# A change to a kernel

A Trainium2 kernel in raw Bass. Each change is traced through the code before it is run; then its result is given, and at the end why.

## The inputs

From the reference program:

~~~python
kernel_name = 'mk_perceiver_d2_seqx_r4_c3dc92'
~~~

The reference program's inputs, by name, type and shape:

~~~text
x: float32 [1, 128, 512]
ctx_2048: float32 [1, 12544, 512]
itok_BxS_0_1023: int32 [1, 128]
L0_xattn_W_kvc: float32 [512, 128]
L0_xattn_W_dq: float32 [512, 192]
L0_xattn_W_uq: float32 [192, 2048]
L0_xattn_W_qr: float32 [192, 1024]
L0_xattn_W_uk: float32 [128, 2048]
L0_xattn_W_kr: float32 [128, 64]
L0_xattn_W_uv: float32 [128, 2048]
L0_xattn_W_o: float32 [2048, 512]
L0_attn_proj_w: float32 [512, 512]
L0_attn_proj_b: float32 [512]
L0_attn_qkv_w: float32 [1536, 512]
L0_attn_qkv_b: float32 [1536]
L0_attn_attn_out_w: float32 [512, 512]
L0_attn_attn_out_b: float32 [512]
L0_attn_ln_g: float32 [512]
L0_attn_ln_b: float32 [512]
L0_attn_in_proj_w: float32 [2048, 512]
L0_attn_conv_w: float32 [1024, 4]
L0_attn_conv_b: float32 [1024]
L0_attn_x_proj_w: float32 [160, 1024]
L0_attn_dt_proj_w: float32 [1024, 128]
L0_attn_dt_proj_b: float32 [1024]
L0_attn_A_log: float32 [1024, 16]
L0_attn_D: float32 [1024]
L0_attn_out_proj_w: float32 [512, 1024]
L0_ffn_w1: float32 [1408, 512]
L0_ffn_w2: float32 [1408, 512]
L0_ffn_w3: float32 [512, 1408]
L1_xattn_wq: float32 [512, 512]
L1_xattn_bq: float32 [512]
L1_xattn_wkv: float32 [1024, 512]
L1_xattn_bkv: float32 [1024]
L1_xattn_wp: float32 [512, 512]
L1_xattn_bp: float32 [512]
L1_attn_wq_a: float32 [512, 384]
L1_attn_q_a_ln_w: float32 [384]
L1_attn_wq_b: float32 [384, 3072]
L1_attn_wkv_a: float32 [512, 192]
L1_attn_kv_a_ln_w: float32 [128]
L1_attn_wkv_b: float32 [128, 4096]
L1_attn_wo: float32 [2048, 512]
L1_ffn_router_w: float32 [32, 512]
L1_ffn_e_bias: float32 [32]
L1_ffn_W_gate: float32 [32, 512, 256]
L1_ffn_W_up: float32 [32, 512, 256]
L1_ffn_W_down: float32 [32, 256, 512]
L1_ffn_shared_gate: float32 [512, 512]
L1_ffn_shared_up: float32 [512, 512]
L1_ffn_shared_down: float32 [512, 512]
~~~

## The kernel

This version passes the check below. Parts that the changes do not touch are left out, as marked.

~~~python
from contextlib import ExitStack
import numpy as np
import concourse.bass as bass
from concourse import mybir
ALU = mybir.AluOpType
ACT = mybir.ActivationFunctionType
F32 = mybir.dt.float32
I32 = mybir.dt.int32
U32 = mybir.dt.uint32
F32R = mybir.dt.float32r
BF16 = mybir.dt.bfloat16
F16 = mybir.dt.float16
AX = mybir.AxisListType.X
P = 128
D = 512
KC = D // P
H = 16
LK = 12544
WIN = 9
TB = 8
NB = P // TB
WK = WIN * TB
FF = 1408
FM = FF // P
DI = 1024
DC = DI // P
# ... lines 27 to 41 stand in the diff
             kb=36736, s=42496, pT=32128, ocT=34176, ohT=38784)
L0A_W = dict(proj=21888, qkv=23936, ao=30080, inp=32128, xp=40320, dt=41600, out=42624, rows=46720)
L0A_T = dict(hT=16896, qkT=17408, v=18432, p=18944, pT=19968, cT=20992, ao=16896,
             u=17408, sz=18456, uc=19480, dl=20504, ud=21528, Bb=22552, Cb=24600, dA=26648,
# ... lines 46 to 54 stand in the diff
MOE_W = dict(ring=25344, router=41344, sg=41472, su=43520, sd=45568, eb=47616)
MOE_T = dict(msk=12288, big=13376, sm=15424, eg=16000, hh=16512, hT=17024, sgt=17536)
BIG = 48768
SLOT = 3072
SLOTS = 4
# ... lines 60 to 62 left out
        self.sem, self.names, self.n = sem, names, 0
        self.at = {name: i + 1 for i, name in enumerate(names)}
        assert len(self.at) == len(names)
    def done(self, name):
        assert self.names[self.n] == name, (self.names[self.n], name)
        self.n += 1
        return self.sem, 1
    def __getitem__(self, name):
        return self.sem, self.at[name]
PE_STEPS = [
# ... lines 73 to 79 stand in the diff
    "qn0 qa0 g1 g3 g5 g7 kb P0 PT0 oc oh0",
    "P1 wr0 z2 cs2 wr1 wr2 y_exp2 eA2 Bb2 Cb2 wt0 wt1 dA0 dA1 dA2 dA3 dA4 dA5 dA6 dA7 wt2",
    "e3",
    "wqT4",
    "qn5 kn5 v5 P5a P5b PT5 o5",
    "rt6 sg6"]
DVE_STEPS = [
    "idx xn0 xT0 qc0 qn0 qr0 qa0 g0 g2 g4 g6 g8 kc kr krT kb sub0 P0 PT0 oc oh0 x1",
# ... lines 88 to 94 stand in the diff
def build(nc, A, out):
    with ExitStack() as st:
        def sb(name, shape, dt=F32):
            return st.enter_context(nc.sbuf_tensor(name, shape, dt))
        def sem(name):
            return st.enter_context(nc.semaphore(name))
        big = sb("big", [P, BIG])
        base = nc.sbuf_base - 4 * BIG
# ... lines 103 to 116 stand in the diff
        cst = sb("cst", [P, 721])
        ones = sb("ones", [P, P])
        cols = sb("cols", [P, 204])
        sc = sb("sc", [P, 128])
# ... lines 121 to 126 left out
        pk = st.enter_context(nc.psum_tensor("pk", [P, 8, 512], F32))
        ident = cst[:, 0:128]
        ropeT = cst[:, 128:256]
        before = cst[:, 256:384]
        causal = cst[:, 384:512]
        ropet = cst[:, 512:640]
        same = cst[:, 640:712]
        jrow = cst[:, 712:721]
        def R(off, *shape, rows=P):
            n = 1
            for s in shape:
                n *= s
            v = big[0:rows, off:off + n]
            if len(shape) == 1:
                return v
            names = "abcd"[:len(shape)]
# ... lines 143 to 151 stand in the diff
        pool_s = Steps(sem("pool_steps"), POOL_STEPS)
# ... lines 153 to 157 left out
        gathered = sem("gathered")
# ... lines 159 to 186 stand in the diff
        hT_done = sem("expert_h_turned")
        hTc_done = sem("expert_hT_copied")
        dn_done = sem("expert_down_done")
        L = loads
        block = st.enter_context(nc.Block())
        @block.sync
        def _(sp):
            def load(dst, name, group):
                sp.dma_start(dst, A[name]).then_inc(L[group], 16)
            load(xres[:, :], "x", "x")
            load(cst[:, :], "cst", "cst")
            sp.dma_start(seg_i[:, 0:1], A["seg"].rearrange("a t -> t a")).then_inc(L["seg"], 16)
            sp.dma_start(seg_i[:, 1:1 + P], A["seg"].broadcast_to([P, P])).then_inc(L["seg"], 16)
# ... lines 200 to 213 left out
            sp.wait_ge(*dve_s["x1"])
            sp.dma_start(R(w["rows"], 4 * D), A["rows0"].broadcast_to([P, 4 * D])).then_inc(L["rows0"], 16)
# ... lines 216 to 222 left out
            sp.wait_ge(*dve_s["x2"])
            w = L1X_W
            load(R(w["wq"], 2048), "wq", "l1x_w")
# ... lines 226 to 248 stand in the diff
            load(R(w["kbv"], 2048), "kbv", "l1a_k")
            load(R(w["wo"], 8192), "wo5", "l1a_o")
            w = MOE_W
            load(R(w["router"], 128), "router", "shared")
# ... lines 253 to 255 left out
            sp.dma_start(R(w["eb"], NE), A["ebias"].broadcast_to([P, NE])).then_inc(L["shared"], 16)
            sp.wait_ge(*pe_s["qp5"])
            GU = 2 * 2 * P * KC
            moe = A["moe"]
            for s in range(SLOTS):
                sp.dma_start(R(MOE_W["ring"] + s * SLOT, GU), moe[s, :, 0:GU]).then_inc(L[f"gate_up{s}"], 16)
                sp.dma_start(R(MOE_W["ring"] + s * SLOT + GU, SLOT - GU), moe[s, :, GU:SLOT]).then_inc(L[f"down{s}"], 16)
            sp.wait_ge(*dve_s["x5"])
            sp.dma_start(R(MOE_T["msk"], 1088), A["moec"].broadcast_to([P, 1088])).then_inc(L["shared"], 16)
            with sp.Fori(1, NE // SLOTS) as i:
                for s in range(SLOTS):
                    weights = moe[bass.ds(i * SLOTS + s, 1)].rearrange("a p n -> (a p) n")
# ... lines 268 to 275 left out
        def _(pool):
# ... lines 277 to 297 left out
            for c in range(DC):
# ... lines 299 to 304 left out
                nc.gpsimd.tensor_tensor(R(t["dB"] + (c % 2) * 2048, NS, P),
                                        ud[:, c, :].unsqueeze(1).broadcast_to([P, NS, P]), Bb,
# ... lines 307 to 354 stand in the diff
        @block.tensor
        def _(pe):
            mm = nc.tensor.matmul
            def turn(dst, src, n=P):
                return nc.tensor.transpose(dst, src, ident[0:n, 0:n])
            def turn_x(k, bank, src=xn, name=None):
                pe.wait_ge(*dve_s[f"xn{k}"])
                for c in range(KC):
                    m = turn(pk[:, bank, c * P:(c + 1) * P], src[:, c * P:(c + 1) * P])
                m.then_inc(*pe_s.done(f"xT{k}"))
            def project_T(bank, w, x, cols_, kcs, m0=0):
                for m_ in range(cols_):
                    for c in range(kcs):
                        m = mm(pk[:, bank + m_ // 4, (m_ % 4) * P:(m_ % 4 + 1) * P],
                               w[:, c, (m0 + m_) * P:(m0 + m_ + 1) * P], x[:, c, :],
                               start=(c == 0), stop=(c == kcs - 1))
                return m
            def project(bank, w, x, n, kcs, n0=0, start=True, stop=True):
                for c in range(kcs):
                    m = mm(pk[:, bank, 0:n], x[:, c, :], w[:, c, n0:n0 + n],
                           start=(start and c == 0), stop=(stop and c == kcs - 1),
                           skip_group_check=not (start and stop))
                return m
# ... lines 378 to 497 left out
            pr = R(t["p"], 8, P)
# ... lines 499 to 502 left out
            pT = R(t["pT"], 8, P)
# ... lines 504 to 555 left out
            project_T(0, R(w["w1"], KC, FF), xT, FM, KC).then_inc(*pe_s.done("x13"))
            project_T(3, R(w["w2"], KC, FF), xT, FM, KC).then_inc(*pe_s.done("x23"))
            pe.wait_ge(*dve_s["h3"])
            pe.wait_ge(*act_s["wt2"])
            project(6, R(w["w3"], FM, D), R(t["h"], FM, P), D, FM).then_inc(*pe_s.done("y3"))
            w, t = L1X_W, L1X_T
            pe.wait_ge(*dve_s["wq4"])
            wq, wp = R(w["wq"], KC, D), R(w["wp"], KC, D)
            for c in range(KC):
                for m_ in range(KC):
                    m = turn(pk[:, c, m_ * P:(m_ + 1) * P], wq[:, m_, c * P:(c + 1) * P])
            m.then_inc(*pe_s.done("wqT4"))
            pe.wait_ge(*dve_s["x3"])
            for c in range(KC):
# ... lines 570 to 696 stand in the diff
            pe.wait_ge(L["l1a_q"], 64)
            project(1, R(w["qa"], KC, 384), xT, 384, KC).then_inc(*pe_s.done("ql5"))
            project(2, R(w["kva"], KC, 256), xT, 256, KC).then_inc(*pe_s.done("ckv5"))
            pe.wait_ge(*dve_s["ql5"])
            ql = R(t["ql"], 3, P)
# ... lines 702 to 706 left out
            turn(pk[:, 4, P:2 * P], R(t["kpe"], P)).then_inc(*pe_s.done("kT5"))
            pe.wait_ge(*dve_s["kT5"])
            qlT = R(t["qlT"], 3, P)
            project_T(0, R(w["qbn"], 3, 2048), qlT, H, 3).then_inc(*pe_s.done("qn5"))
# ... lines 711 to 728 left out
            pr = R(t["p"], H, P)
# ... lines 730 to 736 left out
            v, pT = R(t["v"], H, P), R(t["kn"], H, P)
# ... lines 738 to 757 left out
            def turn_h(e, s):
                hh = R(t["hh"] + (s % 2) * 256, 2, P)
# ... lines 760 to 799 left out
        def _(act):
            def copy(dst, src):
                return nc.scalar.activation(dst, src, ACT.Copy)
# ... lines 803 to 832 left out
            def ternary_round(k, n):
                wk = R(FFN_W[n], 5632)
                nc.scalar.activation(wk, wk, ACT.Identity, scale=sc[:, 112 + k:113 + k],
                                     bias=sc[:, 116:117]).then_inc(*act_s.done(f"wr{k}"))
# ... lines 837 to 862 left out
            for c in range(DC):
# ... lines 864 to 868 left out
                for s in range(NS):
                    m = nc.scalar.activation(dA[:, s, :], dl[:, c, :], ACT.Exp,
                                             scale=cols[:, 76 + c * NS + s:77 + c * NS + s])
# ... lines 872 to 875 left out
            nc.scalar.activation(e[:, 0:1024], pk[:, 0:2, :], ACT.Sigmoid)
# ... lines 877 to 958 stand in the diff
            two("v5", t["v"], 4).then_inc(*act_s.done("v5"))
            for k, half in enumerate("ab"):
                act.wait_ge(*dve_s["sub5" + half])
                p5 = R(t["p"] + 1024 * k, 1024)
                nc.scalar.activation(p5, p5, ACT.Exp, scale=float(192.0 ** -0.5)).then_inc(*act_s.done("P5" + half))
# ... lines 964 to 992 left out
        def _(dve):
            V = nc.vector
            n_chain = [0]
            def link(ins):
                n_chain[0] += 1
                ins.then_inc(dve_chain, 1)
                dve.wait_ge(dve_chain, n_chain[0])
            def step(ins, name):
                ins.then_inc(*dve_s.done(name))
                dve.wait_ge(*dve_s[name])
# ... lines 1003 to 1016 left out
            def bc(ap, *shape):
                return ap.broadcast_to(list(shape))
# ... lines 1019 to 1122 left out
            step(V.tensor_copy(R(t["pT"], 2, 512), pk[:, 0:2, :]), "PT1")
# ... lines 1124 to 1229 left out
            wq, wp = R(L1X_W["wq"], KC, D), R(L1X_W["wp"], KC, D)
# ... lines 1231 to 1238 left out
            dve.wait_ge(L["l1x_kv"], 32)
# ... lines 1240 to 1362 stand in the diff
            link(V.bn_aggr(sc[:, 8:10], bn[:, :]))
# ... lines 1364 to 1367 left out
            dve.wait_ge(L["l1a_k"], 48)
            ql, ckv = R(t["ql"], 384), R(t["ckv"], 256)
# ... lines 1370 to 1381 left out
            step(V.scalar_tensor_tensor(out=ql, in0=ql, scalar=rstd[:, 6:7], in1=R(t["rows"], 384), op0=ALU.mult, op1=ALU.mult), "ql5")
            link(V.scalar_tensor_tensor(out=ckv[:, 0:P], in0=ckv[:, 0:P], scalar=rstd[:, 7:8], in1=R(t["rows"] + 384, P), op0=ALU.mult, op1=ALU.mult))
# ... lines 1384 to 1493 left out
def kernel(**inputs):
    import concourse.bacc as bacc
    from concourse.bass_utils import run_bass_kernel_spmd as run
    I = {k: np.asarray(v) for k, v in inputs.items()}
# ... lines 1498 to 1506 left out
    same = (np.arange(P)[:, None] % TB == np.arange(WK)[None, :] % TB)
# ... lines 1508 to 1546 left out
    kb = I[p + "wkv_b"].reshape(P, H, 2 * P)
# ... lines 1548 to 1564 left out
    A = {k: nc.dram_tensor("in_" + k, v.shape, mybir.dt.from_np(v.dtype), kind="ExternalInput").ap() for k, v in a.items()}
# ... lines 1566 to 1569 left out
~~~

## The check

Each version is built for the chip and then run in the instruction-level simulator with its race detector on. The run must end, and the outputs must be finite and agree with the reference within bounds. A version can fail by a data race, a semaphore race, a deadlock, NaN or inf, wrong values, a read of memory that it has not written, or a refusal by the build. The simulator fills memory that was never written with NaN and refuses most reads of bytes that still belong to an earlier tile.

## Change 1, to the kernel above

~~~diff
--- before.py
+++ after.py
@@ -27,15 +27,13 @@
 NS = 16
 NE = 32
 CAP = 5
-TA, TBB = 4, 3
-STEP = (TA + TBB) * P
-STEPS = LK // STEP
-VW = 97
-VL = 65
+KB = 512
+BLOCKS = (LK + KB - 1) // KB
+KEYS = [min(KB, LK - b * KB) for b in range(BLOCKS)]
+TILES = [n // P for n in KEYS]
+NT = LK // P
 MAGIC = 12582912.0
 NEG = 1.0e30
-SPLITS = [[], [0, 1], [2, 3], [], [0], [1, 2], [3], []]
-SHIFT = 15
 L0X_W = dict(dq=0, uq=768, qr=4864, uk=8960, kr=11008, kvc=11136, uv=11648, wo=13696)
 L0X_T = dict(g=32128, gT=36736, g2=41344, qn=42496, qr=44544, qa=46592,
              kcT=768, kcb=8320, kr=1920, krT=3072, krm=4864, vm=6016, vneg=7168,
@@ -46,9 +44,10 @@
              dB=32128, h=36224, hc=38272)
 FFN_W = dict(w1=0, w2=5632, w3=11264)
 FFN_T = dict(t=16896, e=16896, h=18304)
-L1X_W = dict(raw_kv=33536, wq=42752, wp=44800, rows=46848, ctx=40704)
-L1X_T = dict(v=11264, vf=16696, p=17720, pT=21816, o=22840, m=24392, qf=11264, ql=11776)
-L1X_R = dict(k=0, qs=7168, qh=12288, wh=25344, wl=29440, chA=33536, clA=35584, chB=37632, clB=39168)
+L1X_W = dict(raw_kv=33536, wq=42752, wp=44800, rows=46848, raw=(19712, 21760))
+L1X_T = dict(wqT=8192, k=(0, 2048), v=(4096, 6144), kb=(8192, 10240), vb=(12288, 14336), p=(16384, 18432),
+             oT=20480, rec=20992, qT=23808, mx=41728)
+L1X_R = dict(wh=25344, wl=29440, ch=(33536, 35584), cl=(37632, 39680), mrow=24320, ones=24832, mh=24960)
 L1A_W = dict(qa=25344, qbn=26880, qbp=33024, kva=39168, kbk=0, kbv=2048, wo=4096)
 L1A_T = dict(ql=12288, qlT=12672, ckv=13056, kT=13312, kpe=13568, p=13696, qn=15744, qp=17792,
              kn=19840, v=21888, rows=23936)
@@ -73,7 +72,7 @@
     "xT0 q_latent0 q_nope0 q_rope0 q_abs0 g0 g1 g2 g3 g4 g5 g6 g7 g8 kc kr krT kb S0 PT0 oc oh0 y0",
     "xT1 h1 qk1 v1 S1 PT1 c1 ao1 xT2 u2 gam2 z2 dt2 bc2 dl2 B2 C2 ys0 ys1 ys2 ys3 ys4 ys5 ys6 ys7 y2",
     "xT3 x13 x23 y3",
-    "wqT4 wpT4 xT4 q4 oT4 y4",
+    "wqT4 wpT4 xT4 q4 m4 oq4 oT4 y4",
     "xT5 ql5 ckv5 qlT5 kT5 qn5 qp5 kn5 S5 v5 PT5 o5 y5",
     "xT6 rt6 sg6 su6 sd6 pos6"]
 ACT_STEPS = [
@@ -88,7 +87,7 @@
     "xn1 xT1 h1 qk1 v1 sub1 P1 PT1 c1 ao1 xn2 xT2 wsum2 gam2 u2 conv2 wc0 dtbc2 wc1 dlin2 sp2 delta2 ud2 Bb2 Cb2 "
     "hc0 hc1 hc2 hc3 hc4 hc5 hc6 hc7 y2s y2 wc2 x2",
     "xn3 xT3 wq4 h3 kv4 x3",
-    "wqT4 wpT4 xn4 xT4 q4 o4 oT4 x4",
+    "wqT4 wpT4 xn4 xT4 q4 xm4 m4 on4 o4 oT4 x4",
     "xn5 xT5 ql5 kpe5 kT5 qn5 qp5 kn5 sub5a sub5b v5 P5a P5b PT5 o5 x5",
     "xn6 xT6 sel6 sg6 x6"]
 POOL_STEPS = ["dB0 dB1 dB2 dB3 dB4 dB5 dB6 dB7"]
@@ -103,14 +102,13 @@
         def half_tensor(name, off, *shape):
             return nc.alloc_sbuf_tensor_at(name, [P, *shape], F32R, offset=base + 4 * off)
         r = L1X_R
-        k_stack = [half_tensor("k_stack_a", r["k"], 4, 2, TA * P),
-                   half_tensor("k_stack_b", r["k"] + 8 * TA * P, 4, 2, TBB * P)]
-        q_stack = half_tensor("q_stack", r["qs"], H, 2, P)
-        q_h = half_tensor("q_h", r["qh"], 4, P)
         wkv_h = half_tensor("wkv_h", r["wh"], KC, 2 * D)
         wkv_l = half_tensor("wkv_l", r["wl"], KC, 2 * D)
-        ctx_h = [half_tensor("ctx_h_a", r["chA"], KC, TA * P), half_tensor("ctx_h_b", r["chB"], KC, TBB * P)]
-        ctx_l = [half_tensor("ctx_l_a", r["clA"], KC, TA * P), half_tensor("ctx_l_b", r["clB"], KC, TBB * P)]
+        ctx_h = [half_tensor("ctx_h_a", r["ch"][0], KC, KB), half_tensor("ctx_h_b", r["ch"][1], KC, KB)]
+        ctx_l = [half_tensor("ctx_l_a", r["cl"][0], KC, KB), half_tensor("ctx_l_b", r["cl"][1], KC, KB)]
+        neg_max_rows = half_tensor("neg_max_rows", r["mrow"], 512)
+        ones_r = half_tensor("ones_r", r["ones"], P)
+        neg_max_h = half_tensor("neg_max_h", r["mh"], H)
         xres = sb("xres", [P, D])
         xn = sb("xn", [P, D])
         xT = sb("xT", [P, KC, P])
@@ -143,9 +141,16 @@
             return v.rearrange(f"p ({' '.join(names)}) -> p {' '.join(names)}",
                                **dict(zip(names, shape)))
         rows0 = R(L0A_W["rows"], 4 * D)
-        vs_parts = [R(L1X_T["v"], TA * H * VW // 2).bitcast(BF16).rearrange("p (a b c) -> p a b c", a=TA, b=H),
-                    R(L1X_T["v"] + TA * H * VW // 2, TBB * H * VW // 2).bitcast(BF16).rearrange("p (a b c) -> p a b c", a=TBB, b=H)]
-        pT_parts = R(L1X_T["pT"], 1024).bitcast(F16).rearrange("p (a b c d) -> p a b c d", a=2, b=2, c=4)
+        ctx_raw = [R(o, KC, KB) for o in L1X_W["raw"]]
+        k_new = [R(o, 4, KB) for o in L1X_T["k"]]
+        v_new = [R(o, 4, D) for o in L1X_T["v"]]
+        k_old = [R(o, 4, KB) for o in L1X_T["kb"]]
+        v_old = [R(o, 4, D) for o in L1X_T["vb"]]
+        p_T = [R(o, 4, 512) for o in L1X_T["p"]]
+        qT = R(L1X_T["qT"], 4, P)
+        peak = R(L1X_T["mx"], BLOCKS, H)
+        k_spill = nc.dram_tensor("k_spill", (BLOCKS, P, 4, KB), F32).ap()
+        v_spill = nc.dram_tensor("v_spill", (BLOCKS, P, 4, D), F32).ap()
         pe_s = Steps(sem("pe_steps"), PE_STEPS)
         act_s = Steps(sem("act_steps"), ACT_STEPS)
         dve_s = Steps(sem("dve_steps"), DVE_STEPS)
@@ -159,28 +164,33 @@
         gathered2 = sem("gathered2")
         loads = {n: sem("ld_" + n) for n in (
             "x cst seg l0x_a l0x_b l0x_c l0x_d l0x_o cols rows0 l0a_a l0a_b l0a_c l0a_d w1 w2 w3 l1x_w l1x_kv "
-            "ctx l1a_q l1a_k l1a_o shared gate_up0 gate_up1 gate_up2 gate_up3 down0 down1 down2 down3").split()}
+            "ctx0 ctx1 l1a_q l1a_k l1a_o shared gate_up0 gate_up1 gate_up2 gate_up3 down0 down1 down2 down3").split()}
         stored = sem("stored")
-        s_done = sem("scores_done")
-        k_done = sem("k_projected")
-        k_copied = sem("k_copied")
-        k_upper = sem("k_upper_written")
-        v_done = sem("v_projected")
-        v_copied = sem("values_copied")
-        v_split = sem("v_split")
         ctx_upper = sem("ctx_upper_written")
         ctx_split = sem("ctx_split")
-        pool_chain = sem("pool_chain")
+        proj_done = sem("keys_values_projected")
+        proj_copied = sem("keys_values_copied")
+        k_spilled = [sem("keys_spilled_even"), sem("keys_spilled_odd")]
+        v_spilled = [sem("values_spilled_even"), sem("values_spilled_odd")]
+        s_done = sem("scores_done")
+        max_done = sem("block_max_done")
+        k_back = [sem("keys_loaded_even"), sem("keys_loaded_odd")]
+        v_back = [sem("values_loaded_even"), sem("values_loaded_odd")]
+        st_done = sem("turned_scores_done")
         exp_done = sem("weights_done")
-        negm_done = sem("max_done")
-        corr_done = sem("correction_done")
-        t_done = sem("weights_turned")
-        t_upper = sem("turned_upper_written")
-        t_copied = sem("turned_split")
         pv_done = sem("values_summed")
-        o_scaled = sem("sum_scaled")
-        o_done = sem("sum_taken")
-        loop_chain = sem("loop_chain")
+        first_q = [8 * b for b in range(BLOCKS)]
+        PROJECTED = first_q[-1] + 4 + TILES[-1]
+        def quanta(b):
+            order = []
+            for g in range(4):
+                order.append(("k", g))
+                if g < TILES[b]:
+                    order.append(("v", g))
+            return order
+        def copied_after(b, what, g):
+            return first_q[b] + quanta(b).index((what, g)) + 1
+        first_t = [4 * b for b in range(BLOCKS)]
         gu_done = sem("gate_up_done")
         eg_done = sem("expert_exp_done")
         h_done = sem("expert_h_done")
@@ -226,23 +236,43 @@
             load(R(w["wp"], 2048), "wp", "l1x_w")
             load(R(w["raw_kv"], 4096), "wkv", "l1x_kv")
             sp.dma_start(R(w["rows"], 1024), A["rows4"].broadcast_to([P, 1024])).then_inc(L["l1x_kv"], 16)
-            raw = R(w["ctx"], KC, TA * P)
-            def ctx_tile(start, tiles):
-                sp.dma_start(raw[:, :, 0:tiles * P], A["ctxT"][:, :, bass.ds(start, tiles * P)]).then_inc(L["ctx"], 16)
-            ctx_tile(0, TA)
-            sp.wait_ge(ctx_split, 4)
-            ctx_tile(TA * P, TBB)
-            with sp.Fori(1, STEPS) as i:
-                sp.wait_ge(ctx_split, i * 8)
-                ctx_tile(i * STEP, TA)
-                sp.wait_ge(ctx_split, i * 8 + 4)
-                ctx_tile(i * STEP + TA * P, TBB)
-            sp.wait_ge(k_done, 8 * (STEPS - 1) + 8)
+            def ctx_block(b):
+                sp.dma_start(ctx_raw[b % 2][:, :, 0:KEYS[b]], A["ctxT"][:, :, b * KB:b * KB + KEYS[b]]).then_inc(L[f"ctx{b % 2}"], 16)
+            def spill(b):
+                n, nt = KEYS[b], TILES[b]
+                sp.wait_ge(proj_copied, copied_after(b, "k", 3))
+                sp.dma_start(k_spill[b, :, :, 0:n], k_new[b % 2][:, :, 0:n]).then_inc(k_spilled[b % 2], 16)
+                sp.wait_ge(proj_copied, copied_after(b, "v", nt - 1))
+                sp.dma_start(v_spill[b, :, 0:nt, :], v_new[b % 2][:, 0:nt, :]).then_inc(v_spilled[b % 2], 16)
+            def fetch(b):
+                n, nt = KEYS[b], TILES[b]
+                if b < 2:
+                    sp.wait_ge(*dve_s["q4"])
+                else:
+                    sp.wait_ge(st_done, first_t[b - 1])
+                sp.wait_ge(k_spilled[b % 2], 16 * (b // 2 + 1))
+                sp.dma_start(k_old[b % 2][:, :, 0:n], k_spill[b, :, :, 0:n]).then_inc(k_back[b % 2], 16)
+                if b >= 2:
+                    sp.wait_ge(pv_done, first_t[b - 1])
+                sp.wait_ge(v_spilled[b % 2], 16 * (b // 2 + 1))
+                sp.dma_start(v_old[b % 2][:, 0:nt, :], v_spill[b, :, 0:nt, :]).then_inc(v_back[b % 2], 16)
+            ctx_block(0)
+            ctx_block(1)
+            for b in range(BLOCKS):
+                if b + 2 < BLOCKS:
+                    sp.wait_ge(ctx_split, b + 1)
+                    ctx_block(b + 2)
+                spill(b)
+            fetch(0)
+            fetch(1)
+            sp.wait_ge(proj_done, PROJECTED)
             w = L1A_W
             load(R(w["qa"], 1536), "qa5", "l1a_q")
             load(R(w["kva"], 1024), "kva", "l1a_q")
             load(R(w["qbn"], 6144), "qbn", "l1a_q")
             load(R(w["qbp"], 6144), "qbp", "l1a_q")
+            for b in range(2, BLOCKS):
+                fetch(b)
             sp.wait_ge(*dve_s["x4"])
             sp.dma_start(R(L1A_T["rows"], D), A["rows5"].broadcast_to([P, D])).then_inc(L["l1a_k"], 16)
             load(R(w["kbk"], 2048), "kbk", "l1a_k")
@@ -307,48 +337,11 @@
                                         ALU.mult).then_inc(*pool_s.done(f"dB{c}"))
             inverse_root(3, 3)
             inverse_root(4, 4)
-            raw = R(L1X_W["ctx"], KC, TA * P)
-            tiles = (TA, TBB)
-            vf = R(L1X_T["vf"], 2, 512)
-            def ctx_lower(half, c, before_):
-                n = tiles[half] * P
-                pool.wait_ge(ctx_upper, before_ + 1)
-                nc.gpsimd.tensor_tensor(ctx_l[half][:, c, :], raw[:, c, 0:n], ctx_h[half][:, c, :].bitcast(F32),
-                                        ALU.subtract).then_inc(ctx_split, 1)
-            def v_parts(half, kt, buf, before_):
-                one = ones[:, 0:32].unsqueeze(1).broadcast_to([P, H, 32])
-                v3 = vs_parts[half][:, kt, :, :]
-                x = vf[:, buf, :].rearrange("p (h d) -> p h d", h=H)
-                pool.wait_ge(v_copied, before_ + 1)
-                nc.gpsimd.tensor_tensor(v3[:, :, 0:32], x, one, ALU.mult).then_inc(pool_chain, 1)
-                pool.wait_ge(pool_chain, before_ * 3 + 1)
-                nc.gpsimd.tensor_tensor(x, x, v3[:, :, 0:32], ALU.subtract).then_inc(pool_chain, 1)
-                pool.wait_ge(pool_chain, before_ * 3 + 2)
-                nc.gpsimd.tensor_tensor(v3[:, :, 33:65], x, one, ALU.mult).then_inc(pool_chain, 1)
-                pool.wait_ge(pool_chain, before_ * 3 + 3)
-                nc.gpsimd.tensor_tensor(v3[:, :, 65:97], x, v3[:, :, 33:65], ALU.subtract).then_inc(v_split, 1)
-            for c in range(KC):
-                ctx_lower(0, c, c)
-            for c in range(KC):
-                ctx_lower(1, c, 4 + c)
-            pool.wait_ge(*dve_s["q4"])
-            for g in range(4):
-                v_parts(0, g, g % 2, g)
-            def unit(u, i, last=False):
-                half, g = u // 4, u % 4
-                nxt = 1 - half
-                if not last:
-                    for c in SPLITS[u]:
-                        ctx_lower(half, c, i * 8 + (8 + 4 * half + c))
-                if not (last and half == 1) and g < tiles[nxt]:
-                    v_parts(nxt, g, u % 2, i * 7 + (4 + u if u < 4 else 3 + u))
-            unit(0, 0)
-            with pool.Fori(0, STEPS - 1) as i:
-                for u in range(1, 8):
-                    unit(u, i)
-                unit(0, i + 1)
-            for u in range(1, 8):
-                unit(u, STEPS - 1, last=True)
+            for b in range(BLOCKS):
+                n = KEYS[b]
+                pool.wait_ge(ctx_upper, b + 1)
+                nc.gpsimd.tensor_tensor(ctx_l[b % 2][:, :, 0:n], ctx_raw[b % 2][:, :, 0:n],
+                                        ctx_h[b % 2][:, :, 0:n].bitcast(F32), ALU.subtract).then_inc(ctx_split, 1)
             inverse_root(5, 5)
             inverse_root(6, 6, 2)
             inverse_root(7, 8)
@@ -570,127 +563,109 @@
                 for m_ in range(KC):
                     m = turn(pk[:, 4 + c, m_ * P:(m_ + 1) * P], wp[:, m_, c * P:(c + 1) * P])
             m.then_inc(*pe_s.done("wpT4"))
+            def project_keys(b, g):
+                n = KEYS[b]
+                i = copied_after(b, "k", g) - 1
+                if i >= 4:
+                    pe.wait_ge(proj_copied, i - 3)
+                gs = slice(g * P, (g + 1) * P)
+                for c in range(KC):
+                    for j, (a, x) in enumerate(((wkv_h, ctx_h), (wkv_l, ctx_h), (wkv_h, ctx_l))):
+                        m = mm(pk[:, 4 + i % 4, 0:n], a[:, c, gs], x[b % 2][:, c, 0:n],
+                               start=(c == 0 and j == 0), stop=(c == KC - 1 and j == 2))
+                m.then_inc(proj_done, 1)
+            def project_values(b, kt):
+                i = copied_after(b, "v", kt) - 1
+                if i >= 4:
+                    pe.wait_ge(proj_copied, i - 3)
+                ks = slice(kt * P, (kt + 1) * P)
+                for c in range(KC):
+                    for j, (x, a) in enumerate(((ctx_h, wkv_h), (ctx_h, wkv_l), (ctx_l, wkv_h))):
+                        m = mm(pk[:, 4 + i % 4, :], x[b % 2][:, c, ks], a[:, c, D:2 * D],
+                               start=(c == 0 and j == 0), stop=(c == KC - 1 and j == 2))
+                m.then_inc(proj_done, 1)
+            def scores(b, g):
+                n = KEYS[b]
+                pe.wait_ge(proj_copied, copied_after(b, "k", g))
+                if 4 * b + g:
+                    pe.wait_ge(max_done, 4 * b + g)
+                for j in range(4):
+                    r = slice(32 * j, 32 * j + 32)
+                    m = mm(pk[:, j, 0:n], qT[r, g, :], k_new[b % 2][r, g, 0:n], start=True, stop=True)
+                m.then_inc(s_done, 1)
+            def turned_scores(T):
+                b, kt = T // 4, T % 4
+                if kt == 0:
+                    pe.wait_ge(k_back[b % 2], 16 * (b // 2 + 1))
+                if T >= 2:
+                    pe.wait_ge(exp_done, 2 * T - 1)
+                for j in range(4):
+                    r = slice(32 * j, 32 * j + 32)
+                    mm(pk[:, (4 * T + j) % 6, :], ones_r[r, :], neg_max_rows[r, :], start=True, stop=False,
+                       skip_group_check=True)
+                for g in range(4):
+                    for j in range(4):
+                        r = slice(32 * j, 32 * j + 32)
+                        m = mm(pk[:, (4 * T + j) % 6, g * P:(g + 1) * P], k_old[b % 2][r, g, kt * P:(kt + 1) * P],
+                               qT[r, g, :], start=False, stop=(g == 3), skip_group_check=True)
+                m.then_inc(st_done, 1)
+            def weigh(T):
+                b, kt = T // 4, T % 4
+                if kt == 0:
+                    pe.wait_ge(v_back[b % 2], 16 * (b // 2 + 1))
+                pe.wait_ge(exp_done, 2 * T + 2)
+                for g in range(4):
+                    for j in range(4):
+                        h = 4 * g + j
+                        mm(pk[32 * j:32 * j + 32, 6, g * P:(g + 1) * P], v_old[b % 2][:, kt, 32 * h:32 * h + 32],
+                           p_T[T % 2][:, j, g * P:(g + 1) * P], start=(T == 0 and g == 0), stop=(T == NT - 1),
+                           skip_group_check=True)
+                for j in range(4):
+                    m = mm(pk[32 * j:32 * j + 32, 7, :], ones[:, 0:32], p_T[T % 2][:, j, :], start=(T == 0),
+                           stop=(T == NT - 1), skip_group_check=True)
+                m.then_inc(pv_done, 1)
+            def quantum(b, what, g):
+                (project_keys if what == "k" else project_values)(b, g)
             pe.wait_ge(*dve_s["wqT4"])
             pe.wait_ge(*act_s["wqT4"])
+            pe.wait_ge(*dve_s["wpT4"])
+            pe.wait_ge(*dve_s["kv4"])
+            pe.wait_ge(ctx_split, 1)
+            for what, g in quanta(0):
+                quantum(0, what, g)
             turn_x(4, 0)
             pe.wait_ge(*dve_s["xT4"])
-            pe.wait_ge(*dve_s["wpT4"])
-            project_T(1, R(t["p"], KC, D), xT, 4, KC).then_inc(*pe_s.done("q4"))
-            pr = (R(t["p"], 4, 512), R(t["p"] + 2048, 4, 512))
-            tiles = (TA, TBB)
-            def k_part(half, g, chunks=range(KC), bank=4):
-                n = tiles[half] * P
-                gs = slice(g * P, (g + 1) * P)
-                for c in chunks:
-                    for j, (a, b) in enumerate(((wkv_h, ctx_h), (wkv_l, ctx_h), (wkv_h, ctx_l))):
-                        m = mm(pk[:, bank, 0:n], a[:, c, gs], b[half][:, c, :],
-                               start=(c == 0 and j == 0), stop=(c == KC - 1 and j == 2))
-                if c == KC - 1:
-                    m.then_inc(k_done, 1)
-            def v_part(half, kt, bank=4):
-                ks = slice(kt * P, (kt + 1) * P)
-                for c in range(KC):
-                    for j, (a, b) in enumerate(((ctx_h, wkv_h), (ctx_h, wkv_l), (ctx_l, wkv_h))):
-                        m = mm(pk[:, bank, :], a[half][:, c, ks], b[:, c, D:2 * D],
-                               start=(c == 0 and j == 0), stop=(c == KC - 1 and j == 2))
-                m.then_inc(v_done, 1)
-            pe.wait_ge(ctx_split, 4)
+            project_T(1, R(t["wqT"], KC, D), xT, 4, KC).then_inc(*pe_s.done("q4"))
+            pe.wait_ge(*dve_s["q4"])
+            for b in range(1, BLOCKS):
+                pe.wait_ge(ctx_split, b + 1)
+                for what, g in quanta(b):
+                    quantum(b, what, g)
+                    if what == "k":
+                        scores(b - 1, g)
             for g in range(4):
-                k_part(0, g, bank=4 + g)
-            pe.wait_ge(*dve_s["q4"])
-            for kt in range(4):
-                v_part(0, kt, bank=kt)
-            def next_keys(u, i, chunks):
-                if u == 0:
-                    pe.wait_ge(ctx_split, i * 8 + 8)
-                if u == 4:
-                    pe.wait_ge(ctx_split, i * 8 + 12)
-                pe.wait_ge(v_copied, i * 7 + (4 + u if u < 4 else 3 + u))
-                pe.wait_ge(k_copied, i * 8 + (u + 4))
-                k_part(1 - u // 4, u % 4, chunks)
-            def unit(u, i, first=False, last=False, prev=None):
-                n_ = i * 8 + u
-                half, g = u // 4, u % 4
-                nt = tiles[half]
-                turn_w, weigh, pt = values(*(prev or (u, i)))
-                nxt = 1 - half
-                project_next = not (last and half == 1)
-                if project_next and u != 4:
-                    next_keys(u, i, (0, 1))
-                if not first:
-                    pe.wait_ge(exp_done, n_)
-                    turn_w(0)
-                    turn_w(1)
-                if project_next and u != 4:
-                    k_part(nxt, g, (2, 3))
-                if last and u == 4:
-                    pe.wait_ge(k_copied, n_ + 4)
-                for hh in range(4):
-                    for j in range(2):
-                        m = mm(pk[:, hh, 0:nt * P], q_stack[:, 4 * g + hh, j, :], k_stack[half][:, g, hh // 2, :],
-                               start=(j == 0), stop=(j == 1))
-                m.then_inc(s_done, 1)
-                if not first:
-                    if u == 1:
-                        pe.wait_ge(v_split, i * 7 + 4)
-                    if u == 5:
-                        pe.wait_ge(v_split, i * 7 + 7)
-                    weigh(0)
-                    turn_w(2)
-                    weigh(1)
-                    if pt == 4:
-                        turn_w(3)
-                if u == 3 and not last:
-                    next_keys(4, i, range(KC))
-                if project_next and g < tiles[nxt]:
-                    pe.wait_ge(k_copied, n_ + 5)
-                    v_part(nxt, g)
-                if not first:
-                    for kt in range(2, pt):
-                        weigh(kt)
-            def values(u, i):
-                pu = (u - 1) % 8
-                half, g = pu // 4, pu % 4
-                n_ = i * 8 + (u - 1)
-                tb = i * 28 + (4 * (u - 1) if u <= 4 else 16 + 3 * (u - 5))
-                def turn_w(kt):
-                    for hh in range(4):
-                        m = turn(pk[:, 6 + kt % 2, hh * P:(hh + 1) * P], pr[pu % 2][:, hh, kt * P:(kt + 1) * P])
-                    m.then_inc(t_done, 1)
-                def weigh(kt):
-                    pe.wait_ge(t_copied, tb + kt + 1)
-                    if kt == 0:
-                        pe.wait_ge(o_done, n_ + 1)
-                    for hh in range(4):
-                        for j, cols_ in enumerate((VW, VL)):
-                            m = mm(pk[:, 5, hh * VW:hh * VW + cols_], pT_parts[:, kt % 2, j, hh, :],
-                                   vs_parts[half][:, kt, 4 * g + hh, 0:cols_],
-                                   start=(kt == 0 and hh == 0 and j == 0), stop=(kt == tiles[half] - 1),
-                                   skip_group_check=True)
-                    if kt == tiles[half] - 1:
-                        m.then_inc(pv_done, 1)
-                return turn_w, weigh, tiles[half]
-            unit(0, 0, first=True)
-            with pe.Fori(0, STEPS - 1) as i:
-                for u in range(1, 8):
-                    unit(u, i)
-                unit(0, i + 1, prev=(8, i))
-            for u in range(1, 8):
-                unit(u, STEPS - 1, last=True)
-            turn_w, weigh, pt = values(8, STEPS - 1)
-            pe.wait_ge(exp_done, 8 * STEPS)
-            turn_w(0)
-            turn_w(1)
-            weigh(0)
-            turn_w(2)
-            weigh(1)
-            weigh(2)
+                scores(BLOCKS - 1, g)
+            pe.wait_ge(*dve_s["xm4"])
+            pe.wait_ge(proj_copied, PROJECTED)
+            for g in range(4):
+                m = turn(pk[:, 4, g * P:(g + 1) * P], xn[:, g * P:(g + 1) * P])
+            m.then_inc(*pe_s.done("m4"))
+            pe.wait_ge(*dve_s["m4"])
+            turned_scores(0)
+            for T in range(NT):
+                if T + 1 < NT:
+                    turned_scores(T + 1)
+                weigh(T)
+            pe.wait_ge(*dve_s["on4"])
+            for g in range(4):
+                m = turn(pk[:, 0, g * P:(g + 1) * P], R(t["oT"], 4, P)[:, g, :])
+            m.then_inc(*pe_s.done("oq4"))
             pe.wait_ge(*dve_s["o4"])
             for c in range(KC):
-                m = turn(pk[:, 0, c * P:(c + 1) * P], xn[:, c * P:(c + 1) * P])
+                m = turn(pk[:, 1, c * P:(c + 1) * P], xn[:, c * P:(c + 1) * P])
             m.then_inc(*pe_s.done("oT4"))
             pe.wait_ge(*dve_s["oT4"])
-            project(1, R(w["wq"], KC, D), xT, D, KC).then_inc(*pe_s.done("y4"))
+            project(2, R(w["wq"], KC, D), xT, D, KC).then_inc(*pe_s.done("y4"))
             w, t = L1A_W, L1A_T
             turn_x(5, 0)
             pe.wait_ge(*dve_s["xT5"])
@@ -877,82 +852,48 @@
             nc.scalar.activation(e[:, 1024:FF], pk[:, 2, 0:384], ACT.Sigmoid).then_inc(*act_s.done("e3"))
             t = L1X_T
             act.wait_ge(*pe_s["wqT4"])
-            copy(R(t["p"], 4, 512)[:, 2:4], pk[:, 2:4, :]).then_inc(*act_s.done("wqT4"))
+            copy(R(t["wqT"], 4, 512)[:, 2:4], pk[:, 2:4, :]).then_inc(*act_s.done("wqT4"))
             scale = float(32.0 ** -0.5)
-            pr = (R(t["p"], 4, 512), R(t["p"] + 2048, 4, 512))
-            tiles = (TA, TBB)
-            M = R(t["m"], 5, 16)
-            raw = R(L1X_W["ctx"], KC, TA * P)
-            vf = R(t["vf"], 2, 512)
-            def ctx_high(half, c):
-                nc.scalar.activation(ctx_h[half][:, c, :], raw[:, c, 0:tiles[half] * P], ACT.Copy).then_inc(ctx_upper, 1)
-            def k_high(half, g, before_, bank=4):
-                n = tiles[half] * P
-                act.wait_ge(k_done, before_ + 1)
-                for tile, r in ((0, slice(0, 64)), (1, slice(64, 128))):
-                    m = nc.scalar.activation(k_stack[half][r, g, tile, :], pk[r, bank, 0:n], ACT.Identity,
-                                             bias=cols[r, 72 + g:73 + g])
-                    m.then_inc(k_upper, 1)
-            def v_copy(buf, before_, same_buffer=False, bank=4):
-                act.wait_ge(v_done, before_ + 1)
-                if not isinstance(before_, int) or before_ >= 2:
-                    act.wait_ge(v_split, before_ if same_buffer else before_ - 1)
-                copy(vf[:, buf, :], pk[:, bank, :]).then_inc(v_copied, 1)
-            def turned(u, i, kt):
-                pu = (u - 1) % 8
-                tb = i * 28 + (4 * (u - 1) if u <= 4 else 16 + 3 * (u - 5))
-                if kt < tiles[pu // 4]:
-                    act.wait_ge(t_done, tb + kt + 1)
-                    copy(pT_parts[:, kt % 2, 0, :, :].rearrange("p a b -> p (a b)"), pk[:, 6 + kt % 2, :]).then_inc(t_upper, 1)
-            def unit(u, i, first=False, last=False, prev=None):
-                n_ = i * 8 + u
-                half, g = u // 4, u % 4
-                n = tiles[half] * P
-                if not first:
-                    turned(*(prev or (u, i)), 0)
-                    turned(*(prev or (u, i)), 1)
-                if not (last and half == 1):
-                    k_high(1 - half, g, n_ + 4)
-                if not first:
-                    turned(*(prev or (u, i)), 2)
-                    turned(*(prev or (u, i)), 3)
-                act.wait_ge(negm_done, n_ + 1)
-                nc.scalar.activation(M[:, 3, 4 * g:4 * g + 4], M[:, 2, 4 * g:4 * g + 4], ACT.Exp,
-                                     scale=scale).then_inc(corr_done, 1)
-                for hh in range(4):
-                    if hh == 2 and not (last and half == 1) and g < tiles[1 - half]:
-                        v_copy(u % 2, i * 7 + (4 + u if u < 4 else 3 + u), same_buffer=(u == 4))
-                    m = nc.scalar.activation(pr[u % 2][:, hh, 0:n], pk[:, hh, 0:n], ACT.Exp,
-                                             bias=M[:, 1, 4 * g + hh:4 * g + hh + 1], scale=scale)
-                m.then_inc(exp_done, 1)
-                if not last:
-                    for c in SPLITS[u]:
-                        if c == 0:
-                            act.wait_ge(L["ctx"], i * 32 + (48 + 16 * half))
-                            act.wait_ge(v_done, i * 7 + (4 if half == 0 else 7))
-                            act.wait_ge(k_done, i * 8 + (4 if half == 0 else 8))
-                        ctx_high(half, c)
-            act.wait_ge(L["ctx"], 16)
+            def ctx_high(b):
+                n = KEYS[b]
+                act.wait_ge(L[f"ctx{b % 2}"], 16 * (b // 2 + 1))
+                if b >= 2:
+                    act.wait_ge(proj_done, first_q[b - 1])
+                nc.scalar.activation(ctx_h[b % 2][:, :, 0:n], ctx_raw[b % 2][:, :, 0:n], ACT.Copy).then_inc(ctx_upper, 1)
+            def take(b, what, g):
+                i = copied_after(b, what, g) - 1
+                act.wait_ge(proj_done, i + 1)
+                if what == "k":
+                    if b >= 2 and g == 0:
+                        act.wait_ge(k_spilled[b % 2], 16 * (b // 2))
+                        act.wait_ge(s_done, 4 * (b - 1))
+                    n = KEYS[b]
+                    m = nc.scalar.activation(k_new[b % 2][:, g, 0:n], pk[:, 4 + i % 4, 0:n], ACT.Identity,
+                                             bias=cols[:, 72 + g:73 + g])
+                else:
+                    if b >= 2 and g == 0:
+                        act.wait_ge(v_spilled[b % 2], 16 * (b // 2))
+                    m = copy(v_new[b % 2][:, g, :], pk[:, 4 + i % 4, :])
+                m.then_inc(proj_copied, 1)
+            def weights(T):
+                act.wait_ge(st_done, T + 1)
+                if T >= 2:
+                    act.wait_ge(pv_done, T - 1)
+                for half in range(2):
+                    b0 = (4 * T + 2 * half) % 6
+                    nc.scalar.activation(p_T[T % 2][:, 2 * half:2 * half + 2, :], pk[:, b0:b0 + 2, :], ACT.Exp,
+                                         scale=scale).then_inc(exp_done, 1)
             act.wait_ge(*dve_s["kv4"])
-            for c in range(KC):
-                ctx_high(0, c)
-            act.wait_ge(L["ctx"], 32)
-            for c in range(KC):
-                ctx_high(1, c)
             act.wait_ge(L["cols"], 16)
-            for g in range(4):
-                k_high(0, g, g, bank=4 + g)
-            for kt in range(4):
-                v_copy(kt % 2, kt, bank=kt)
-            unit(0, 0, first=True)
-            with act.Fori(0, STEPS - 1) as i:
-                for u in range(1, 8):
-                    unit(u, i)
-                unit(0, i + 1, prev=(8, i))
-            for u in range(1, 8):
-                unit(u, STEPS - 1, last=True)
-            for kt in range(4):
-                turned(8, STEPS - 1, kt)
+            ctx_high(0)
+            ctx_high(1)
+            for b in range(BLOCKS):
+                for i, (what, g) in enumerate(quanta(b)):
+                    take(b, what, g)
+                    if i == 1 and b >= 1 and b + 1 < BLOCKS:
+                        ctx_high(b + 1)
+            for T in range(NT):
+                weights(T)
             t = L1A_T
             two("qn5", t["qn"], 0).then_inc(*act_s.done("qn5"))
             two("kn5", t["kn"], 0).then_inc(*act_s.done("kn5"))
@@ -1240,123 +1181,47 @@
             raw_kv = R(L1X_W["raw_kv"], KC, 2 * D)
             link(V.tensor_copy(wkv_h[:, :, :], raw_kv))
             step(V.tensor_tensor(wkv_l[:, :, :], raw_kv, wkv_h[:, :, :].bitcast(F32), ALU.subtract), "kv4")
-            V.memset(q_stack[:, :, :, :].rearrange("p a b c -> p (a b c)").bitcast(F32), 0.0)
-            V.memset(R(L1X_T["o"], H * VW), 0.0)
             dve.wait_ge(*pe_s["y3"])
             step(V.tensor_tensor(xres[:, :], pk[:, 6, :], xres[:, :], ALU.add), "x3")
             w, t = L1X_W, L1X_T
             wq, wp = R(w["wq"], KC, D), R(w["wp"], KC, D)
             dve.wait_ge(*pe_s["wqT4"])
-            step(V.tensor_copy(R(t["p"], 2, 512), pk[:, 0:2, :]), "wqT4")
+            step(V.tensor_copy(R(t["wqT"], 2, 512), pk[:, 0:2, :]), "wqT4")
             dve.wait_ge(*pe_s["wpT4"])
             step(V.tensor_copy(R(w["wq"], 4, 512), pk[:, 4:8, :]), "wpT4")
             layernorm(4, xres[:, :], xn[:, :], None)
             fake_quant([xn[:, :]], 16, "xn4")
             copy_xT(4, 0)
             dve.wait_ge(*pe_s["q4"])
-            qf, ql = R(t["qf"], 4, P), R(t["ql"], 4, P)
-            link(V.tensor_tensor(qf, pk[:, 1, :].rearrange("p (m t) -> p m t", m=4),
-                                 bc(cols[:, 68:72].unsqueeze(2), P, 4, P), ALU.add))
-            link(V.tensor_copy(q_h[:, :, :], qf))
-            link(V.tensor_tensor(ql, qf, q_h[:, :, :].bitcast(F32), ALU.subtract))
-            for hh in range(4):
-                src = slice(32 * hh, 32 * hh + 32)
-                for r0 in (32 * (hh % 2), 64 + 32 * (hh % 2)):
-                    for j, x in enumerate((q_h[src, :, :].bitcast(F32), ql[src, :, :])):
-                        m = V.tensor_copy(q_stack[r0:r0 + 32, hh:H:4, j, :], x)
-            link(m)
-            for vp in vs_parts:
-                for kt in range(vp.shape[1]):
-                    m = V.memset(vp[:, kt, :, 32:33].rearrange("p a b -> p (a b)"), 1.0)
-            link(m)
-            M = R(t["m"], 5, 16)
-            V.memset(M[:, 4, :], 0.0).then_inc(o_done, 1)
-            step(V.memset(M[:, 0, :], -3.0e38), "q4")
-            O = R(t["o"], H, VW)
-            scale = float(32.0 ** -0.5)
-            tiles = (TA, TBB)
-            def k_low(half, g, before_, bank=4):
-                n = tiles[half] * P
-                for tile, src, dst in ((0, slice(0, 64), slice(64, 128)), (1, slice(64, 128), slice(0, 64))):
-                    dve.wait_ge(k_upper, before_ * 2 + (1 + tile))
-                    m = V.scalar_tensor_tensor(out=k_stack[half][dst, g, tile, :], in0=pk[src, bank, 0:n],
-                                               scalar=cols[src, 72 + g:73 + g],
-                                               in1=k_stack[half][src, g, tile, :].bitcast(F32),
-                                               op0=ALU.add, op1=ALU.subtract)
-                m.then_inc(k_copied, 1)
-            for g in range(4):
-                k_low(0, g, g, bank=4 + g)
-            def unit(u, i, last=False, first=False, prev=None):
-                n_ = i * 8 + u
-                half, g = u // 4, u % 4
-                n = tiles[half] * P
-                h4 = slice(4 * g, 4 * g + 4)
-                nxt = 1 - half
-                project_next = not (last and half == 1)
-                if not first:
-                    turned_low(*(prev or (u, i)), 0)
-                    turned_low(*(prev or (u, i)), 1)
-                if project_next:
-                    k_low(nxt, g, n_ + 4)
-                dve.wait_ge(s_done, n_ + 1)
-                V.tensor_reduce(M[:, 4, h4], pk[:, 0:4, 0:n], AX, ALU.max).then_inc(loop_chain, 1)
-                dve.wait_ge(loop_chain, n_ * 4 + 1)
-                V.tensor_tensor(M[:, 4, h4], M[:, 4, h4], M[:, 0, h4], ALU.max).then_inc(loop_chain, 1)
-                dve.wait_ge(loop_chain, n_ * 4 + 2)
-                V.tensor_tensor(M[:, 2, h4], M[:, 0, h4], M[:, 4, h4], ALU.subtract).then_inc(loop_chain, 1)
-                V.tensor_scalar(M[:, 1, h4], M[:, 4, h4], -scale, SHIFT * float(np.log(2.0)), ALU.mult,
-                                ALU.add).then_inc(negm_done, 1)
-                dve.wait_ge(loop_chain, n_ * 4 + 3)
-                V.tensor_copy(M[:, 0, h4], M[:, 4, h4]).then_inc(loop_chain, 1)
-                dve.wait_ge(loop_chain, n_ * 4 + 4)
-                if not first:
-                    turned_low(*(prev or (u, i)), 2)
-                    turned_low(*(prev or (u, i)), 3)
-                if not first:
-                    scale_sum(*(prev or (u, i)))
-                    take_sum(*(prev or (u, i)))
-            def turned_low(u, i, kt):
-                pu = (u - 1) % 8
-                tb = i * 28 + (4 * (u - 1) if u <= 4 else 16 + 3 * (u - 5))
-                if kt < tiles[pu // 4]:
-                    dve.wait_ge(t_upper, tb + kt + 1)
-                    V.tensor_tensor(pT_parts[:, kt % 2, 1, :, :].rearrange("p a b -> p (a b)"), pk[:, 6 + kt % 2, :],
-                                    pT_parts[:, kt % 2, 0, :, :].rearrange("p a b -> p (a b)"),
-                                    ALU.subtract).then_inc(t_copied, 1)
-            def scale_sum(u, i):
-                g = (u - 1) % 4
-                h4 = slice(4 * g, 4 * g + 4)
-                dve.wait_ge(corr_done, i * 8 + u)
-                V.tensor_tensor(O[:, h4, :], O[:, h4, :], bc(M[:, 3, h4].unsqueeze(2), P, 4, VW), ALU.mult).then_inc(o_scaled, 1)
-            def take_sum(u, i):
-                g = (u - 1) % 4
-                h4 = slice(4 * g, 4 * g + 4)
-                dve.wait_ge(pv_done, i * 8 + u)
-                dve.wait_ge(o_scaled, i * 8 + u)
-                V.tensor_tensor(O[:, h4, :], pk[:, 5, 0:4 * VW].rearrange("p (h d) -> p h d", h=4), O[:, h4, :], ALU.add).then_inc(o_done, 1)
-            unit(0, 0, first=True)
-            with dve.Fori(0, STEPS - 1) as i:
-                for u in range(1, 8):
-                    unit(u, i)
-                unit(0, i + 1, prev=(8, i))
-            for u in range(1, 8):
-                unit(u, STEPS - 1, last=True)
-            for kt in range(4):
-                turned_low(8, STEPS - 1, kt)
-            scale_sum(8, STEPS - 1)
-            take_sum(8, STEPS - 1)
-            dve.wait_ge(o_done, 8 * STEPS + 1)
-            link(V.reciprocal(sc[:, 16:32], O[:, :, 32]))
-            link(V.tensor_tensor(O[:, :, 33:65], O[:, :, 33:65], O[:, :, 65:97], ALU.add))
-            link(V.tensor_tensor(O[:, :, 0:32], O[:, :, 0:32], O[:, :, 33:65], ALU.add))
-            link(V.tensor_tensor(xn[:, :].rearrange("p (h d) -> p h d", h=H), O[:, :, 0:32],
-                                 bc(sc[:, 16:32].unsqueeze(2), P, H, 32), ALU.mult))
-            link(V.tensor_tensor(xn[:, :], xn[:, :], R(w["rows"], D), ALU.add))
+            step(V.tensor_tensor(qT, pk[:, 1, :].rearrange("p (m t) -> p m t", m=4),
+                                 bc(cols[:, 68:72].unsqueeze(2), P, 4, P), ALU.add), "q4")
+            link(V.memset(xn[:, :], 0.0))
+            link(V.memset(ones_r[:, :].bitcast(F32), 1.0))
+            for b in range(BLOCKS):
+                for g in range(4):
+                    dve.wait_ge(s_done, 4 * b + g + 1)
+                    V.tensor_reduce(peak[:, b, 4 * g:4 * g + 4], pk[:, 0:4, 0:KEYS[b]], AX, ALU.max).then_inc(max_done, 1)
+            dve.wait_ge(max_done, 4 * BLOCKS)
+            link(V.tensor_reduce(sc[:, 16:32], peak.rearrange("p b h -> p h b"), AX, ALU.max))
+            link(V.tensor_scalar(sc[:, 32:48], sc[:, 16:32], -1.0, None, ALU.mult))
+            link(V.tensor_copy(neg_max_h[:, :], sc[:, 32:48]))
+            link(V.tensor_tensor(sc[:, 48:64], sc[:, 32:48], neg_max_h[:, :].bitcast(F32), ALU.subtract))
+            parts = xn[:, :].rearrange("p (g j r) -> p g j r", g=4, j=4)
+            link(V.tensor_copy(parts[:, :, :, 0], sc[:, 32:48].rearrange("p (g j) -> p g j", g=4)))
+            link(V.tensor_tensor(parts[:, :, :, 0], parts[:, :, :, 0], sc[:, 48:64].rearrange("p (g j) -> p g j", g=4), ALU.subtract))
+            step(V.tensor_copy(parts[:, :, :, 1], sc[:, 48:64].rearrange("p (g j) -> p g j", g=4)), "xm4")
+            dve.wait_ge(*pe_s["m4"])
+            step(V.tensor_copy(neg_max_rows[:, :], pk[:, 4, :]), "m4")
+            dve.wait_ge(pv_done, NT)
+            link(V.reciprocal(R(t["rec"], 512), pk[:, 7, :]))
+            step(V.tensor_tensor(R(t["oT"], 512), pk[:, 6, :], R(t["rec"], 512), ALU.mult), "on4")
+            dve.wait_ge(*pe_s["oq4"])
+            link(V.tensor_tensor(xn[:, :], pk[:, 0, :], R(w["rows"], D), ALU.add))
             fake_quant([xn[:, :]], 32, "o4")
             dve.wait_ge(*pe_s["oT4"])
-            step(V.tensor_copy(xT[:, :, :].rearrange("p a b -> p (a b)"), pk[:, 0, :]), "oT4")
+            step(V.tensor_copy(xT[:, :, :].rearrange("p a b -> p (a b)"), pk[:, 1, :]), "oT4")
             dve.wait_ge(*pe_s["y4"])
-            link(V.tensor_tensor(xres[:, :], pk[:, 1, :], xres[:, :], ALU.add))
+            link(V.tensor_tensor(xres[:, :], pk[:, 2, :], xres[:, :], ALU.add))
             step(V.tensor_tensor(xres[:, :], xres[:, :], R(w["rows"] + D, D), ALU.add), "x4")
             w, t = L1A_W, L1A_T
             link(V.bn_stats(bn[:, :], xres[:, :]))
~~~

### Trace

1. The diff, in its order.
 - Constants: KB=512 blocks. 12544 = 24·512 + 256, so BLOCKS=25, TILES ends in 2, NT=98.
 - L1X maps: new offsets for ctx_raw, k_new, v_new, k_old, v_old, p_T, oT, rec, qT and peak, plus the F32R tensors `neg_max_rows`, `ones_r`, `neg_max_h`.
 - Step lists: PE gains m4 and oq4; DVE gains xm4, m4 and on4.
 - Views and two DRAM spill tensors; new semaphores, with parity pairs for spill and load.
 - SP: context loads, spills, fetches and the L1A loads.
 - Pool: one context subtraction per block.
 - PE: projections in banks 4–7, scores in 0–3, turned scores in 0–5, sums in 6 and 7.
 - ACT: ctx_high, take, weights. DVE: maxima, the negated maximum, the final division.

2. Space in `big`, in words. k_new is 0–4096, v_new 4096–8192, k_old 8192–12288, v_old 12288–16384, p_T 16384–20480, oT 20480–20992, rec 20992–21504. Raw is 19712–23808, qT 23808–24320, neg_max_rows 24320–24832, ones_r to 24960, neg_max_h to 24976. Overlaps are p_T, oT and rec with raw, wqT (8192–10240) with k_old, and raw_kv with ch. ACT reaches `weights` after every ctx_high, and st_done follows PE's wait for 198 copies, which needs the last Pool split. fetch waits `q4`, which follows the read of wqT. ctx_high comes after ACT's `kv4` wait. These overlaps are ordered.

3. Context ring. Is ctx_raw overwritten early? `sp.wait_ge(ctx_split, b + 1)` precedes ctx_block(b+2), and Pool's split follows ACT's ctx_upper, so both readers are finished. ctx_high(2) waits proj_done ≥ first_q[1] = 8, all of block 0, before ctx_h[0] is rewritten; Pool's ctx_l write follows it through ctx_upper.

4. Projection ring. Quantum i uses bank 4+i%4 and waits proj_copied ≥ i−3 from i=4. For i=4 that is 1, the copy of quantum 0. For i=197 it is 194, which is quantum 193 in the same bank. The first four quanta follow `pe.wait_ge(*dve_s["wpT4"])`, which empties banks 4–7. The last count is 192+4+2 = 198 = PROJECTED.

5. Spills and fetches. Can two DMAs of one parity be in flight on one semaphore? take(b) for b≥2 waits k_spilled ≥ 16·(b//2) before block b is copied, hence before its spill; values do the same. For b=2 that is 16, for b=24 it is 192. k_new is also held by s_done ≥ 4(b−1), which covers scores of block b−2. fetch(2) waits st_done ≥ 4 and pv_done ≥ 4, so block 0's k_old and v_old are free and their loads were consumed. The DRAM read waits the spill's full count, as the Trainium skill's DMA page requires for a dependent transfer.

6. Can the queues cycle? SP needs ctx_split 1 for ctx_block(2), then copies of block 0. PE runs block 0 after ctx_split 1, while ACT takes its quanta and runs ctx_high(2) inside block 1. SP has already issued ctx_block(2) by then. fetch(0) and fetch(1) precede the PROJECTED wait, and later fetches depend only on st_done and pv_done, which PE advances. No cycle appears.

7. Scores. Row tile j writes bank j, so the four row tiles stay in different banks. Trip 4b+g waits max_done = 4b+g, so DVE has read the previous maxima. The first trip follows `q4`, which emptied bank 1, and xT4 emptied bank 0.

8. Maximum path. parts[...,0] becomes neg−lo and parts[...,1] becomes lo; xn was zeroed. After the turn, partition 32j holds the high part and 32j+1 the low part, so `ones_r[r, :]` times `neg_max_rows[r, :]` adds the negated maximum over 32 rows. ones_r is memset before xm4. The values are consistent and the written bytes precede their reads.

9. Turned scores, bank by bank: `pk[:, (4 * T + j) % 6, :]`. T=0 uses 0,1,2,3. T=1 uses 4,5,0,1. T=2 uses 2,3,4,5. T=3 uses 0–3 again. ACT reads T's banks in two halves, each followed by exp_done +1: T=0 reads 0–1 (count 1), then 2–3 (count 2).

10. Is each bank emptied before reuse? The wait is `if T >= 2: pe.wait_ge(exp_done, 2 * T - 1)`. T=2 waits 3: banks 2–3 were emptied at 2 and banks 4–5 at 3, so it holds. T=3 waits 5: banks 0–1 emptied at 4, banks 2–3 at 5. T=97 waits 193, the first half of T=96, by the same pattern. T=1 needs count 1 for banks 0 and 1, which is exactly 2·1−1, but the condition skips T=1.

11. Does another line cover T=1? PE's order is turned_scores(0), then in trip T=0 turned_scores(1), then weigh(0). The only other wait inside turned_scores is k_back, taken at kt=0; T=1 has kt=1. `pe.wait_ge(exp_done, 2 * T + 2)` sits in weigh(0), after turned_scores(1) has been issued. The loop's preceding waits (`m4`, PROJECTED) say nothing about ACT's exponentials.

12. ACT side: weights(0) waits st_done ≥ 1, raised by the last matmul of turned_scores(0), then reads banks 0 and 1. PE goes straight on to T=1, whose `start=True` matmuls write banks 0 and 1 for j=2 and 3. Nothing orders that write against ACT's read. The PSUM page of the Trainium skill says a TensorE write and a ScalarE read of one bank and quadrant collide without arbitration.

13. Remaining places. Weigh accumulates in banks 6 and 7 after all copies; column tile j clears only its own quadrant, at g=0 of T=0. p_T reuse waits pv_done ≥ T−1, which covers T−2. The final division waits pv_done = 98, and feature order 32h+d matches the turn. L1A loads wait for PROJECTED, after the last use of wkv, ch and cl.

14. Weighing: the rings, spills, layout and values trace consistently. The unguarded reuse of banks 0 and 1 by the second turned tile is present on every schedule, since no semaphore path links the two accesses. The expected failure is a race on PSUM between PE and ACT, reported before any output comparison.

Verdict before the run: it fails with a data race (chance of passing: 4 in 100).

### Result

The version failed with a data race.

~~~text
PsumBankConflict: PSUM bank conflict (core 0): PE WRITE(pk) and the earlier PE WRITE(pk) both use PSUM bank 0, partitions 0-31, and nothing orders them: the earlier instruction is PE instruction #3567 and engine PE is only synchronized with PE instructions through #3550. PSUM collision: two Tensor Engine matmuls from different row tiles (stationary operands at SBUF partitions 0 and 64, tiling mode 32x128) write the same PSUM bank quadrant (partitions 0-127 and 0-127) without ordering. The PE array runs different row tiles of one tiling mode concurrently; on trn2 this is NRT error 1004 (PSUM_COLLISION) at 4 or more fp32 columns per matmul and silently wrong sums at 1-2 columns.
Prior Instruction I-4689 :  PE Matmult out=[dt.float32@pk_set+384:[[4096, 128], [1, 128]]] in=[dt.float32@big_set+24192:[[48768, 32], [1, 128]], dt.float32@big_set+9728:[[48768, 32], [1, 128]]] start_tensor_calc=False stop_tensor_calc=True tile_size=(32, 128) tile_position=(0, 0) 
Current Instruction I-4695 :  PE Matmult out=[dt.float32@pk_set:[[4096, 128], [1, 512]]] in=[dt.float32r@neg_max_rows_55_set+32768:[[512, 32], [1, 512]], dt.float32r@ones_r_56_set+8192:[[128, 32], [1, 128]]] start_tensor_calc=True stop_tensor_calc=False tile_size=(32, 128) tile_position=(64, 0) 
~~~

## Trying a fix

Steps 10 to 12 found the missing wait. The message shows its PE side: I-4689 is row tile 0 of T=0 in bank 0, and I-4695, #3695 aside, is T=1's `ones_r` matmul there from partition 64. The repair extends the `exp_done` wait to T=1.

~~~diff
--- before.py
+++ after.py
@@ -598,5 +598,5 @@
                 if kt == 0:
                     pe.wait_ge(k_back[b % 2], 16 * (b // 2 + 1))
-                if T >= 2:
+                if T >= 1:
                     pe.wait_ge(exp_done, 2 * T - 1)
                 for j in range(4):
~~~

At T=1 the wait asks for count 1, which ACT raises after st_done 1 and after reading banks 0 and 1. That orders both the earlier matmuls and the read before the new writes. ACT needs nothing from T=1 for this count, so no cycle arises. Later tiles keep their waits. The remaining risk is a fault hidden behind this one, in the weighing, spills or numerics, none of which shows in the printed lines. Chance of passing: 82 in 100.

The patched version passed the check.

The pass bears out the missing wait at T=1. The patch cures the fault, though it was not run on a chip. It also holds T=1's writes to banks 4 and 5 for ACT's first half, an overlap given up. "#3695 aside" is false: no such number is in the message; its only instruction numbers with # are 3567 and 3550.

## Why change 1 failed

The deciding rule, in the message and on the PSUM page of the Trainium skill alike, is that different row tiles of one tiling mode must not write one bank and quadrant unordered. Before the change the scores in banks 0–3 contracted over all 128 partitions, and `pe.wait_ge(exp_done, n_)` stood before each reuse. A chip can be harmed: for two such writes at once that page reports error 1004 at four or more columns per matmul, and a read by ACT that collides with a matmul's write mostly gets wrong data.

The trace in hindsight. Steps 10 and 11 decided it: the wait skipped at T=1 is what the patched version adds. The pair was named otherwise. Step 14 expects "a race on PSUM between PE and ACT"; the report is PE against PE. Step 7 noted that row tiles stay in different banks for the scores, yet steps 9 to 12 did not apply that to the six-bank rotation. The ACT hazard of step 12 follows from the code, but no run reports it; the same wait closes it. The pass fits the closings of steps 2 to 8 and 13 as far as the check sees. Step 6's "only" leaves out fetch's waits on `k_spilled` and `v_spilled`; SP has issued every spill before the first fetch, so its conclusion stands.

To carry over. When row-tiled matmuls of one tiling mode rotate through PSUM banks, list bank and row tile for the first trips, and check that a wait or an explicit drain stands before a quadrant of a bank passes to another row tile, and a wait before it is rewritten while another engine may still read it, the trip that a guard skips included.
